# A change to a kernel

A Trainium2 kernel in raw Bass. Each change is traced through the code before it is run; then its result is given, and at the end why.

## The inputs

From the reference program:

~~~python
kernel_name = 'mk_vit_tower_d2_tok_img1024_r4_d8ce14'
~~~

The reference program's inputs, by name, type and shape:

~~~text
x: float32 [16, 3, 96, 96]
L0_tok_W_lin: float32 [256, 768]
L0_tok_b_lin: float32 [256]
L0_tok_class_token: float32 [1, 1, 256]
L0_tok_position_embeddings: float32 [1, 37, 256]
L0_attn_w_q: float32 [256, 1024]
L0_attn_w_k: float32 [256, 1024]
L0_attn_w_v: float32 [256, 1024]
L0_attn_w_o: float32 [1024, 256]
L0_attn_rel_bias_table: float32 [32, 16]
L0_ffn_router_w: float32 [7, 256]
L0_ffn_w_gate: float32 [7, 256, 1024]
L0_ffn_w_up: float32 [7, 256, 1024]
L0_ffn_w_down: float32 [7, 1024, 256]
L0_ffn_sw_gate: float32 [1, 256, 1024]
L0_ffn_sw_up: float32 [1, 256, 1024]
L0_ffn_sw_down: float32 [1, 1024, 256]
L1_attn_W_delta: float32 [256, 256]
L1_attn_b_delta: float32 [256]
L1_attn_W_value: float32 [256, 256]
L1_attn_b_value: float32 [256]
L1_ffn_W_r: float32 [256, 256]
L1_ffn_W_k: float32 [256, 256]
L1_ffn_W_v: float32 [256, 256]
L1_ffn_mu_r: float32 [256]
L1_ffn_mu_k: float32 [256]
~~~

## The kernel

This version passes the check below. Parts that the changes do not touch are left out, as marked.

~~~python
import math
from contextlib import ExitStack
import numpy as np
import concourse.bass as bass
from concourse import mybir
F32 = mybir.dt.float32
F32R = mybir.dt.float32r
ACT = mybir.ActivationFunctionType
ALU = mybir.AluOpType
AX = mybir.AxisListType
P = 128
B = 16
# ... lines 13 to 15 left out
T = NP + 1
N = B * T
# ... lines 18 to 21 left out
HEADS = 16
DH = 64
INNER = HEADS * DH
HP = INNER // P
# ... lines 26 to 28 left out
HID = 1024
# ... lines 30 to 32 left out
C = 2
NC = N // C
# ... lines 35 to 38 left out
VG = 5
NT = 640
TT = NT // P
TA = NC // P
T2 = 2 * T
RT = 64
QR = RT + T
VR = T2 + T
SC = 8 * T2
# ... lines 48 to 50 left out
W1 = KD * HID
BUCKETS = 32
EPS = 1e-5
MC = [(0, 0), (1, 0), (0, 1), (1, 1)]
PB_POS, PB_CLS, PB_BLIN, PB_BD, PB_BV, PB_MUR, PB_MUK, PB_WR = 0, 74, 76, 78, 80, 82, 84, 86
PB = PB_WR + KD * E
CB_OH, CB_ID, CB_TRI = 0, 100, 100 + P
# ... lines 58 to 66 left out
BACK = KH * C - FRONT
# ... lines 68 to 71 left out
def pat(a, off, *dims):
    return bass.AP(a.tensor, a.offset + off, [list(a.ap[0])] + [list(d) for d in dims])
def vit_tower(nc, blocks, par, const, table, w_q, w_k, w_v, w_o, w_gate, w_up, w_down, w_l1, out):
    ctx = ExitStack()
    with ctx:
        def sb(name, cols, dt=F32):
            return ctx.enter_context(nc.sbuf_tensor(name, [P, cols], dt))
        def sem(name):
            return ctx.enter_context(nc.semaphore(name))
        ws = sb("w_stage", 3 * W1)
        vreg = sb("v_region", PAIRS * INNER)
        hT = sb("hT", KD * N)
        xnf = sb("xn_f32", KD * NT)
        xc = sb("x_centred", KD * N)
        sq = sb("x_squared", KD * N)
        rstd = sb("rstd", N)
        eps = sb("eps", 1)
        qb = sb("q_buf", 2 * NT)
        kb = sb("k_buf", 2 * N)
# ... lines 91 to 97 stand in the diff
        ones = sb("ones_over_d", P)
        zero = sb("zeros", P)
        blank = sb("blank_rows", 2 * D)
        small = sb("small", 24)
        wh = sb("w_hi", 3 * W1, F32R)
        wl = sb("w_lo", 3 * W1, F32R)
        cr = sb("c_region", 2 * HP * N, F32R)
        xs = sb("xn_split", 2 * KD * NT, F32R)
        xh, xl = xs[:, 0:KD * NT], xs[:, KD * NT:2 * KD * NT]
        ps = ctx.enter_context(nc.psum_tensor("ps", [P, 8, 512], F32))
# ... lines 108 to 110 left out
        PW = KF * NPC * C
# ... lines 112 to 117 left out
        def patch_at(k, c):
            return slice((k * C + c) * NPC, (k * C + c + 1) * NPC)
        patch_h, patch_l = cr[:, 0:PW], cr[:, PW:2 * PW]
        v_all = vreg[:, :]
# ... lines 122 to 125 left out
        V_ROWS = (VR, VR, P, 3 * T + T - 2 * GIVEN, P)
# ... lines 127 to 129 left out
        def v_half(g, n):
            if V_PAIR[g] is None:
                return sq[0:V_ROWS[g], n * 512:(n + 1) * 512]
            o = V_PAIR[g] * INNER + n * 512
            return v_all[0:V_ROWS[g], o:o + 512]
        def v_tokens(g, k):
# ... lines 136 to 138 left out
            return (x[:, k * NT + V_FIRST[g] * T:k * NT + V_FIRST[g] * T + r] for x in (xh, xl))
        def v_rows_of(pair, r0, n):
            return v_all[r0:r0 + n, pair * INNER:(pair + 1) * INNER]
        ctx_h, ctx_l = cr[:, 0:HP * N], cr[:, HP * N:2 * HP * N]
# ... lines 143 to 186 left out
        ident = cb[:, CB_ID:CB_ID + P]
# ... lines 188 to 194 left out
        s = {n: sem(n) for n in (
# ... lines 196 to 199 left out
            "pt_mm pt_ev ctx_mm ctx_hi ctx_lo wo_mm "
# ... lines 201 to 208 left out
        d_late = [sem(f"d_late{i}") for i in range(C)]
        d_vm = [sem(f"d_vm{i}") for i in range(C)]
        d_w = [sem(f"d_w{i}") for i in range(3)]
        w_hi = [sem(f"w_hi{i}") for i in range(3)]
# ... lines 213 to 220 left out
        def bank(k, cols=512, off=0):
            return ps[:, k, off:off + cols]
# ... lines 223 to 230 left out
        def piece(a, n, rows=KH):
            if n == "dn":
                return a[:, 2 * W1:2 * W1 + rows * D]
            return pat(a[:], (n[0] == "u") * W1 + int(n[1]) * (HID // 2), [HID, KD], [1, HID // 2])
        def tokens(t):
            return min(P, N - t * P)
        def columns(a, p, h):
            return pat(a[:], p * W1 + h * (INNER // 2), [INNER, KD], [1, INNER // 2])
        def unit(u):
            return (u // KH, u % KH) if u < KH else (1, u - KH + KH * C - FRONT if u < FRONT else u - FRONT)
# ... lines 241 to 251 stand in the diff
            return 4 if n == 1 else 6
        def var_bank(L, c):
            if L == 1:
                return bank(6, NC, P * c)
            return bank((4 if L != 2 else 5) + 2 * c, NC)
        def mean_bank(L, c):
            if L == 2:
                return bank(4 + 2 * c, NC)
            if (L, c) == (0, 1):
                return bank(7, NC)
            return bank(6, NC, P) if L == 1 and c == 1 else bank(2 * c, NC)
        STEPS = [(L, c) for L in range(4) for c in range(C)]
# ... lines 264 to 271 left out
        def _(sp):
# ... lines 273 to 276 left out
            for i in range(C):
                r = slice(KF * FB + i * KF // C * NPC, KF * FB + (i + 1) * KF // C * NPC)
# ... lines 279 to 281 left out
            def gather_tokens(g, *pieces):
                at = 0
                for o, n in pieces:
                    sp.dma_start(pat(xv, 2 * KD * P * (g - 3) + at, [P, 2 * KD], [1, n]).bitcast(F32),
                                 pat(xs[:], o, [NT, 2 * KD], [1, n]).bitcast(F32)).then_inc(s["d_xv"], 16)
                    at += n
            def part(p):
                return ws[:, p * W1:(p + 1) * W1]
# ... lines 290 to 299 left out
            sp.wait_ge(s["gap_set"], 1)
# ... lines 301 to 307 left out
            sp.dma_start(part(2).rearrange("p (k n) -> p k n", k=HP), rows(w_o, HP)).then_inc(d_w[2], 16)
            def evicted(g):
                sp.wait_ge(s["v_ev_act"], g + 1)
                sp.wait_ge(s["v_ev_dve"], g + 1)
            def move(c, pair, to, rows):
                sp.dma_start(v_all[to:to + rows.shape[0], pair * INNER:(pair + 1) * INNER], rows).then_inc(d_vm[c], 16)
# ... lines 314 to 325 left out
            sp.wait_ge(s["gap_set"], 4)
# ... lines 327 to 358 left out
            sp.wait_ge(s["sc_ev"], 5)
            load("g0", 0)
            sp.wait_ge(s["sc_ev"], 6)
            fill_rows(1)
            sp.wait_ge(w_lo[1], 1)
            sp.wait_ge(s["sc_ev"], 7)
            load("u0", 0)
            sp.wait_ge(s["sc_ev"], 8)
            fill_rows(2)
            sp.wait_ge(s["sc_ev"], 9)
            load("g1", 0)
            sp.wait_ge(s["sc_ev"], 10)
            fill_rows(3)
            sp.wait_ge(s["sc_ev"], 11)
            load("u1", 0)
            sp.wait_ge(w_lo[2], 2)
            for i in range(2):
                sp.wait_ge(s["sc_ev"], 12 + 2 * i)
# ... lines 377 to 379 left out
            sp.wait_ge(s["sc_ev"], 15)
# ... lines 381 to 402 left out
            sp.dma_start(ws[:, 2 * W1 + KH // 2 * D:2 * W1 + KH // 2 * D + KD * D],
# ... lines 404 to 410 left out
            send(0, 1, 1)
            sp.wait_ge(s["out_ok"], 1)
            send(1, KD, 1)
            sp.wait_ge(s["d_out"], 16 * 3)
        @block.gpsimd
        def _(pool):
            g = nc.gpsimd
            g.memset(zero[:], 0.0).then_inc(s["const_set"], 1)
            g.memset(ones[:], 1.0 / D).then_inc(s["const_set"], 1)
            g.memset(eps[:], EPS).then_inc(s["const_set"], 1)
# ... lines 421 to 427 stand in the diff
            def half_low(n, e):
                pool.wait_ge(hi_e[n], e + 1)
                for k in range(KD):
                    o = W1 + k * HID + int(n[1]) * (HID // 2)
                    r = slice(o, o + HID // 2)
                    w = g.tensor_tensor(wl[:, r], ws[:, r], wh[:, r].bitcast(F32), ALU.subtract)
                w.then_inc(lo_e[n], 1)
            def down_low(e, rows=KH):
                pool.wait_ge(hi_e["dn"], e + 1)
                for k in range(0, rows, 2):
                    r = slice(2 * W1 + k * D, 2 * W1 + (k + 2) * D)
                    w = g.tensor_tensor(wl[:, r], ws[:, r], wh[:, r].bitcast(F32), ALU.subtract)
                w.then_inc(lo_e["dn"], 1)
            for p in (2, 1, 0):
                h = 0 if p == 2 else 1
                pool.wait_ge(w_hi[p], 2)
                if p == 1:
                    pool.wait_ge(s["ln_lo"], 2)
                for k in range(KD):
                    o = p * W1 + k * INNER + h * (INNER // 2)
# ... lines 448 to 470 stand in the diff
            for k in range(KD):
                if k == 1:
                    pool.wait_ge(s["gate_mul"], 1)
                r = slice(W1 + k * HID + HID // 2, W1 + (k + 1) * HID)
                w = g.tensor_tensor(wl[:, r], ws[:, r], wh[:, r].bitcast(F32), ALU.subtract)
            w.then_inc(lo_e["u1"], 1)
            pool.wait_ge(s["d_zero"], 80)
            for t in range(TT):
                pool.wait_ge(s["rows_set"], 1 if t < TA else 2)
                pool.wait_ge(s["xt_ok"], (1, 1, 2, 2, 3)[t])
# ... lines 481 to 505 left out
            with pool.Else():
                def dense_expert(e):
                    def weigh(u):
                        pool.wait_ge(s["gate_mul"], e * 16 + (u + 1 - BACK))
                        pool.wait_ge(s["hid_lo"], e * 16 + (u - 1 - BACK))
                        g.tensor_tensor(wprod_b[:, (u % 2) * NC:(u % 2 + 1) * NC],
                                        prod_b[:, (u % 2) * NC:(u % 2 + 1) * NC],
                                        cbe[:, (u // 8) * NC:(u // 8 + 1) * NC], ALU.mult).then_inc(s["weighted"], 1)
                    def low(u):
                        pool.wait_ge(s["hid_hi"], e * 16 + (u + 1 - BACK))
                        g.tensor_tensor(hid_l[:, (u % 4) * NC:(u % 4 + 1) * NC],
                                        wprod_b[:, (u % 2) * NC:(u % 2 + 1) * NC],
                                        hid_h[:, (u % 4) * NC:(u % 4 + 1) * NC].bitcast(F32),
                                        ALU.subtract).then_inc(s["hid_lo"], 1)
# ... lines 520 to 540 left out
            for c in range(C):
                for m in range(KD):
                    pool.wait_ge(s["ln_xn"], 8 + 2 * c + m)
                    g.tensor_scalar(pat(tmp[4], m * N + c * NC, [T, BC], [1, T]),
                                    pat(xnf[:], m * XW + c * BC * (T + 1), [T + 1, BC], [1, T]),
                                    small[:, 4 + m:5 + m], None, ALU.mult).then_inc(s["mixr_mul"], 1)
            for i, (m, c) in enumerate(MC[:3]):
                r = slice(m * N + c * NC, m * N + (c + 1) * NC)
                pool.wait_ge(s["gated"], i + 1)
                g.tensor_tensor(tmp[5][:, r], hT[:, r], tmp[2][:, r], ALU.add).then_inc(s["out0_ok"], 1)
        @block.scalar
        def _(act):
# ... lines 553 to 556 left out
            def output_high(i):
                r = slice(2 * W1 + i * W1 // 4, 2 * W1 + (i + 1) * W1 // 4)
                act.wait_ge(d_w[2], 32)
                a.activation(wh[:, r], ws[:, r], ACT.Copy).then_inc(w_hi[2], 1)
            def columns_high(p, h):
                act.wait_ge(d_w[p], 16)
                a.activation(columns(wh, p, h), columns(ws, p, h), ACT.Copy).then_inc(w_hi[p], 1)
            for k in range(FULL, KF):
                act.wait_ge(d_patch[k], 16)
                a.activation(wh[:, k * D:(k + 1) * D], wlin_s(k), ACT.Copy).then_inc(s["tok_hi"], 1)
                a.activation(patch_h[:, patch_at(k, 0)], patch_s(k, 0), ACT.Copy).then_inc(s["tok_hi"], 1)
            for k in range(FULL, KF):
                act.wait_ge(d_late[k // (KF // C)], 16)
                a.activation(patch_h[:, patch_at(k, 1)], patch_s(k, 1), ACT.Copy).then_inc(s["tok_hi"], 1)
# ... lines 571 to 580 left out
            def root(L, c):
                r = rstd[:, c * NC:(c + 1) * NC]
                act.wait_ge(s["ln_var"], 2 * L + c + 1)
                a.activation(r, var_bank(L, c), ACT.Ln, bias=eps[:, 0:1]).then_inc(s["ln_log"], 1)
                act.wait_ge(s["ln_log"], 2 * L + c + 1)
                a.activation(r, r, ACT.Exp, scale=-0.5).then_inc(s["ln_rs"], 1)
            def high(L, c):
                act.wait_ge(s["ln_xn"], 2 * L + c + 1)
                a.activation(chunk(xh[:], c, NT), chunk(xnf[:], c, NT), ACT.Copy).then_inc(s["ln_hi"], 1)
            def v_evac(g):
                act.wait_ge(s["v_mm"], 2 * g + 1)
                a.activation(v_half(g, 0), ps[0:V_ROWS[g], v_bank(g, 0), :], ACT.Copy).then_inc(s["v_ev_act"], 1)
# ... lines 593 to 602 left out
            v_evac(0)
# ... lines 604 to 606 left out
            v_evac(1)
            root(0, 1)
            high(0, 1)
            def q_evac(n):
                hp, c = n // 2, n % 2
                act.wait_ge(s["q_mm"], n + 1)
                if hp >= 2:
                    act.wait_ge(s["sc_mm"], 2 * hp - 2)
                a.activation(qb[:, (hp % 2) * NT + c * NC:(hp % 2) * NT + (c + 1) * NC], bank(qk_bank(n), NC),
                             ACT.Copy).then_inc(s["q_ev"], 1)
            def k_evac(n):
                hp, c = n // 2, n % 2
                act.wait_ge(s["k_mm"], n + 1)
                if hp >= 2:
                    act.wait_ge(s["sc_mm"], 2 * hp - 2)
                a.activation(kb[:, (hp % 2) * N + c * NC:(hp % 2) * N + (c + 1) * NC], bank(qk_bank(n) + 1, NC),
                             ACT.Copy).then_inc(s["k_ev"], 1)
# ... lines 624 to 654 stand in the diff
            def shared_down_high(i, done):
                h = slice(2 * W1 + i * W1 // 2, 2 * W1 + (i + 1) * W1 // 2)
                act.wait_ge(d_e["dn"], 32)
                a.activation(wh[:, h], ws[:, h], ACT.Copy).then_inc(done, 1)
            for n in ("g0", "u0", "u1", "g1"):
                piece_high(n, 0)
            square(1, 0)
            root(1, 0)
            high(1, 0)
            preload(ACT.Silu, 7)
# ... lines 665 to 673 left out
            def shared_high(u):
# ... lines 675 to 677 left out
                a.activation(hid_h[:, (u % 4) * NC:(u % 4 + 1) * NC], prod_b[:, (u % 2) * NC:(u % 2 + 1) * NC],
                             ACT.Copy).then_inc(s["hid_hi"], 1)
            def tokens_copy(i):
                n0, n1, b, o = XT[i]
                act.wait_ge(s["xt_mm"], i + 1)
                a.activation(xt_f[:, n0 * P:n1 * P], bank(b, (n1 - n0) * P, o), ACT.Copy).then_inc(s["xt_ok"], 1)
# ... lines 684 to 703 left out
            def weight_exponentials():
                act.wait_ge(s["rt_shift"], 1)
                a.activation(ex, ex, ACT.Exp).then_inc(s["rt_exp"], 1)
            def rows_high(e):
                act.wait_ge(s["xg_mm"], e)
                a.activation(xg(e)[0], turned(e), ACT.Copy).then_inc(s["g_xh"], 1)
# ... lines 710 to 719 left out
            def back_high(i):
                act.wait_ge(s["b_mul"], i + 1)
                a.activation(bh_h[:, i * NC:(i + 1) * NC], prod_k[:, (i % 2) * NC:(i % 2 + 1) * NC],
                             ACT.Copy).then_inc(s["b_hi"], 1)
# ... lines 724 to 735 left out
            def dense_expert(e):
                def high(u):
                    act.wait_ge(s["weighted"], e * 16 + (u - 13))
                    act.wait_ge(s["dn_mm"], e * 16 + (u - 3 - BACK))
                    a.activation(hid_h[:, (u % 4) * NC:(u % 4 + 1) * NC], wprod_b[:, (u % 2) * NC:(u % 2 + 1) * NC],
                                 ACT.Copy).then_inc(s["hid_hi"], 1)
# ... lines 742 to 747 left out
            with act.If(act.value_load(count_i[0:1, 0:1]) <= HELD):
                def gathered_expert(e):
# ... lines 750 to 754 left out
                    def high(i):
                        act.wait_ge(s["g_mul"], x * 4 + (i + 1))
                        a.activation(gh_h[:, i * G:(i + 1) * G], prod_g[:, (i % 2) * G:(i % 2 + 1) * G],
                                     ACT.Copy).then_inc(s["g_hi"], 1)
# ... lines 759 to 791 left out
                    a.activation(y_s[0:SP, o:o + D], bank(4, D)[0:SP, :], ACT.Copy).then_inc(s["y_ok"], 1)
# ... lines 793 to 829 left out
            def delta(c, m):
# ... lines 831 to 833 left out
                a.activation(tmp[0][:, r], bank(4 + i, NC), ACT.Sigmoid,
                             bias=pb[:, PB_BD + m:PB_BD + m + 1]).then_inc(s["ra_sig"], 1)
                act.wait_ge(s["ra_sig"], 2 * i + 1)
                a.activation(tmp[2][:, r], tmp[0][:, r], ACT.Copy, scale=-1.0, bias=1.0).then_inc(s["ra_sig"], 1)
            def previous(c, m):
                act.wait_ge(s["ln_xn"], 8 + 2 * c + m)
                a.activation(pat(tmp[1], m * N + c * NC, [T, BC], [1, T]),
                             pat(xnf[:], m * XW + c * BC * (T + 1), [T + 1, BC], [1, T]),
                             ACT.Copy, scale=small[:, 6 + m:7 + m]).then_inc(s["mix_mul"], 1)
# ... lines 843 to 878 left out
        def _(dve):
# ... lines 880 to 885 left out
            def sub(o, x, hi):
                return v.tensor_tensor(o, x, hi.bitcast(F32), ALU.subtract)
            def columns_low(p, h, ready):
                dve.wait_ge(w_hi[p], ready)
                sub(columns(wl, p, h), columns(ws, p, h), columns(wh, p, h)).then_inc(w_lo[p], 1)
            def patch_low(k, c, split):
                dve.wait_ge(s["tok_hi"], split)
                sub(patch_l[:, patch_at(k, c)], patch_s(k, c), patch_h[:, patch_at(k, c)]).then_inc(s["tok_lo"], 1)
            SPLIT0 = 2 * (KF - FULL)
            for k in range(FULL, KF):
                r = slice(k * D, (k + 1) * D)
                dve.wait_ge(s["tok_hi"], 2 * (k - FULL) + 1)
                sub(wl[:, r], wlin_s(k), wh[:, r]).then_inc(s["tok_lo"], 1)
# ... lines 899 to 904 left out
            def embedded(i):
                m, c = MC[i]
                dve.wait_ge(s["tok_mm"], i + 1)
                v.scalar_tensor_tensor(out=pat(hT[:], m * N + c * NC + 1, [T, BC], [1, NP]),
# ... lines 909 to 911 left out
                                       op0=ALU.add, op1=ALU.add).then_inc(s["h_ready"], 1)
            def centre(L, c):
                dve.wait_ge(s["ln_mean"], 2 * L + c + 1)
                if (L, c) in FINE:
                    for m in range(KD):
                        v.tensor_tensor(rows_of(xc, c, m), rows_of(hT, c, m), mean_bank(L, c),
                                        ALU.subtract).then_inc(s["ln_xc"], 1)
                else:
                    v.tensor_tensor(chunk(xc[:], c), chunk(hT[:], c), pat(mean_bank(L, c), 0, [0, KD], [1, NC]),
                                    ALU.subtract).then_inc(s["ln_xc"], 1)
            def normal(L, c):
                dve.wait_ge(s["ln_rs"], 2 * L + c + 1)
                if (L, c) in FINE:
                    for m in range(KD):
                        v.tensor_tensor(xnf[:, m * NT + c * NC:m * NT + (c + 1) * NC], rows_of(xc, c, m),
                                        rstd[:, c * NC:(c + 1) * NC], ALU.mult).then_inc(s["ln_xn"], 1)
                else:
                    v.tensor_tensor(chunk(xnf[:], c, NT), chunk(xc[:], c), pat(rstd[:], c * NC, [0, KD], [1, NC]),
                                    ALU.mult).then_inc(s["ln_xn"], 1)
            def low(L, c):
                dve.wait_ge(s["ln_hi"], 2 * L + c + 1)
                sub(chunk(xl[:], c, NT), chunk(xnf[:], c, NT), chunk(xh[:], c, NT)).then_inc(s["ln_lo"], 1)
            def v_evac(g):
                dve.wait_ge(s["v_mm"], 2 * g + 2)
                v.tensor_copy(v_half(g, 1), ps[0:V_ROWS[g], v_bank(g, 1), :]).then_inc(s["v_ev_dve"], 1)
# ... lines 937 to 949 left out
            low(0, 0)
            columns_low(1, 0, 1)
            centre(0, 1)
            columns_low(0, 0, 1)
            v_evac(0)
            normal(0, 1)
            v_evac(1)
            low(0, 1)
            dve.wait_ge(s["d_const"], 16)
            v.memset(sel, 0.0).then_inc(s["sel_set"], 1)
# ... lines 960 to 995 stand in the diff
            def add_attention(i):
                m, c = MC[i]
                r = slice(m * N + c * NC, m * N + (c + 1) * NC)
                dve.wait_ge(s["wo_mm"], i + 1)
                v.tensor_tensor(hT[:, r], hT[:, r], bank(6 - 2 * c + m, NC), ALU.add).then_inc(s["h_ready"], 1)
            def shared_down_low(i, ready, done):
                h = slice(2 * W1 + i * W1 // 2, 2 * W1 + (i + 1) * W1 // 2)
                dve.wait_ge(ready, 1)
                sub(wl[:, h], ws[:, h], wh[:, h]).then_inc(done, 1)
            add_attention(0)
# ... lines 1006 to 1012 left out
            gt, eq = sreg[:, 1800:2045], sreg[:, 2045:2290]
# ... lines 1014 to 1016 left out
            def shared_low(u):
# ... lines 1018 to 1021 left out
                sub(hid_l[:, r], prod_b[:, (u % 2) * NC:(u % 2 + 1) * NC], hid_h[:, r]).then_inc(s["hid_lo"], 1)
# ... lines 1023 to 1025 left out
            def rank_experts(t0, t1):
# ... lines 1027 to 1032 left out
                link(v.tensor_tensor(pat(eq, 0, *three), pat(eq, 0, *three),
                                     pat(cb[:], CB_TRI, [0, n], [E, E], [1, E]), ALU.mult))
                link(v.tensor_tensor(gt[:, 0:n * 49], gt[:, 0:n * 49], eq[:, 0:n * 49], ALU.add))
                link(v.tensor_reduce(rank[:, r], pat(gt, 0, [E, n * E], [1, E]), AX.X, ALU.add))
                link(v.tensor_scalar(selm[:, r], rank[:, r], 1.5, None, ALU.is_lt))
                v.tensor_tensor(pat(sel, t0 * 8, [8, n], [1, E]), pat(selm, t0 * E, [E, n], [1, E]),
                                pat(rcb, RB_REAL + t0, [1, n], [0, E]), ALU.mult).then_inc(s["sel_set"], 1)
            def shift_logits():
                link(v.tensor_reduce(mx5, pat(lg, 0, [8, TT], [1, E]), AX.X, ALU.max))
                v.tensor_tensor(pat(ex, 0, [E, TT], [1, E]), pat(lg, 0, [8, TT], [1, E]),
                                pat(mx5, 0, [1, TT], [0, E]), ALU.subtract).then_inc(s["rt_shift"], 1)
            def token_weights():
# ... lines 1045 to 1049 left out
                v.tensor_tensor(pat(comb, 0, [8, TT], [1, E]), pat(ex, 0, [E, TT], [1, E]),
                                pat(sm5, 0, [1, TT], [0, E]), ALU.mult).then_inc(s["comb_set"], 1)
# ... lines 1052 to 1087 left out
            def add_shared(i, done):
                m, c = MC[i]
                r = slice(m * N + c * NC, m * N + (c + 1) * NC)
                v.tensor_tensor(hT[:, r], hT[:, r], bank(4 + i, NC), ALU.add).then_inc(done, 1)
# ... lines 1092 to 1094 left out
            for u in range(FRONT):
# ... lines 1096 to 1100 left out
                v.tensor_tensor(prod_b[:, r], silu_b[:, r], bank(2 * (u % 2) + 1, NC),
                                ALU.mult).then_inc(s["gate_mul"], 1)
# ... lines 1103 to 1137 left out
            def back_mul(i):
# ... lines 1139 to 1143 left out
                v.tensor_tensor(prod_k[:, r], silu_k[:, r], bank(2 * (i % 2) + 1, NC), ALU.mult).then_inc(s["b_mul"], 1)
# ... lines 1145 to 1148 left out
            def weigh(t):
# ... lines 1150 to 1152 left out
                v.scalar_tensor_tensor(out=back0[0:n, o:o + D], in0=back0[0:n, o:o + D],
                                       scalar=tok_w[0:n, t:t + 1], in1=back1[0:n, o:o + D],
                                       op0=ALU.mult, op1=ALU.add).then_inc(s["mixed"], 1)
# ... lines 1156 to 1162 left out
            def dense_expert(e):
                for u in range(16):
# ... lines 1165 to 1167 left out
                    v.tensor_tensor(prod_b[:, r], silu_b[:, r], bank(2 * (u % 2) + 1, NC),
                                    ALU.mult).then_inc(s["gate_mul"], 1)
            link(v.tensor_scalar(small[:, 4:8], pb[:, PB_MUR:PB_MUR + 4], -1.0, 1.0, ALU.mult, ALU.add))
            linked = chain[0]
            with dve.If(dve.value_load(count_i[0:1, 0:1]) <= HELD):
# ... lines 1173 to 1188 left out
                def gathered_expert(e):
                    x, final = e - 1, e == E
                    def gate(i):
                        dve.wait_ge(s["g_silu"], x * 4 + (i + 1))
                        v.tensor_tensor(pat(prod_g, (i % 2) * G, [SLOTS, 2], [1, SLOTS]),
                                        pat(silu_g, (i % 2) * G, [SLOTS, 2], [1, SLOTS]),
                                        pat(bank(2 * (i % 2)), SLOTS, [512, 2], [1, SLOTS]),
                                        ALU.mult).then_inc(s["g_mul"], 1)
# ... lines 1197 to 1217 left out
                    if final:
                        v.tensor_reduce(slot_w, pat(sq[:], 0, [N, ST], [1, N]), AX.X, ALU.add).then_inc(s["slot_ok"], 1)
# ... lines 1220 to 1224 left out
                    if final:
                        dve.wait_ge(s["slot_ok"], 2)
                        for st in range(ST):
                            dve.wait_ge(s["yw_hi"], st + 1)
                            r = slice(st * D, (st + 1) * D)
                            v.scalar_tensor_tensor(out=yw_l[0:SP, r], in0=bank(4 + st, D)[0:SP, :],
                                                   scalar=slot_w[0:SP, st:st + 1],
                                                   in1=yw_h[0:SP, r].bitcast(F32), op0=ALU.mult,
                                                   op1=ALU.subtract).then_inc(s["yw_lo"], 1)
# ... lines 1234 to 1249 left out
                def add_merged(m, c):
                    r = slice(m * N + c * NC, m * N + (c + 1) * NC)
                    v.tensor_tensor(hT[:, r], hT[:, r], bank(4 + 2 * c + m, NC), ALU.add).then_inc(s["h_ready"], 1)
# ... lines 1253 to 1271 left out
            with dve.Else():
# ... lines 1273 to 1286 left out
                with dve.Fori(2, NX) as e:
# ... lines 1288 to 1290 left out
                    sub(piece(wl, "dn"), piece(ws, "dn"), piece(wh, "dn")).then_inc(lo_e["dn"], 1)
# ... lines 1292 to 1319 left out
            def add_state(c, m, scanned):
                r = slice(m * N + c * NC, m * N + (c + 1) * NC)
                dve.wait_ge(s["dve_chain"], scanned)
                v.tensor_tensor(hT[:, r], hT[:, r], tmp[3][:, r], ALU.add).then_inc(s["h_ready"], 1)
            def normal_spread(c):
                dve.wait_ge(s["ln_rs"], 7 + c)
                for m in range(KD):
                    v.tensor_tensor(pat(xnf[:], m * XW + c * BC * (T + 1) + 1, [T + 1, BC], [1, T]),
                                    pat(xc[:], m * N + c * NC, [T, BC], [1, T]),
                                    pat(rstd[:], c * NC, [T, BC], [1, T]), ALU.mult).then_inc(s["ln_xn"], 1)
            def mix(c, k, m):
# ... lines 1331 to 1333 left out
                v.scalar_tensor_tensor(out=pat(tmp[2 + k], m * N + c * NC, [T, BC], [1, T]),
# ... lines 1335 to 1337 left out
                                       op0=ALU.mult, op1=ALU.add).then_inc(s["mix_ok"], 1)
            def relu_square(c):
                dve.wait_ge(s["k_relu"], c + 1)
                dve.wait_ge(s["mix_ok"], 4 * c + 4)
                v.tensor_tensor(chunk(tmp[4], c), chunk(tmp[1], c), chunk(tmp[1], c), ALU.mult).then_inc(s["k_sq"], 1)
# ... lines 1343 to 1366 left out
            for i, (m, c) in enumerate(MC):
# ... lines 1368 to 1373 left out
                else:
                    link(w)
                    v.tensor_tensor(tmp[5][:, r], hT[:, r], tmp[2][:, r], ALU.add).then_inc(s["out_ok"], 1)
        @block.tensor
        def _(pe):
            mm = nc.tensor.matmul
# ... lines 1380 to 1438 left out
            def value(g, n):
                if g >= 2:
                    pe.wait_ge(s["v_ev_act"] if n == 0 else s["v_ev_dve"], g)
                for k in range(KD):
                    x_h, x_l = v_tokens(g, k)
                    w_ = slice(2 * W1 + k * INNER + n * 512, 2 * W1 + k * INNER + (n + 1) * 512)
                    w = three(ps[0:V_ROWS[g], v_bank(g, n), :], x_h, x_l, wh[:, w_], wl[:, w_], k == 0, k == KD - 1)
                w.then_inc(s["v_mm"], 1)
# ... lines 1447 to 1452 left out
            value(0, 1)
            pe.wait_ge(s["up_lo"], 1)
            value(1, 0)
            variance(0, 1)
            value(1, 1)
            pe.wait_ge(s["bias_ev"], 1)
            pe.wait_ge(s["d_const"], 16)
            def project(hp, c, j):
                n = 2 * hp + c
                if n >= 2:
                    pe.wait_ge(s["q_ev"] if j == 0 else s["k_ev"], n)
                if n == HP:
                    pe.wait_ge(s["up_lo"], 3)
                for k in range(KD):
                    w_ = slice(j * W1 + k * INNER + hp * P, j * W1 + k * INNER + (hp + 1) * P)
                    x_ = slice(k * NT + c * NC, k * NT + (c + 1) * NC)
                    w = three(bank(qk_bank(n) + j, NC), wh[:, w_], wl[:, w_], xh[:, x_], xl[:, x_], k == 0, k == KD - 1)
                w.then_inc(s["q_mm"] if j == 0 else s["k_mm"], 1)
            pe.wait_ge(w_lo[0], 1)
            pe.wait_ge(w_lo[1], 1)
            for c in range(C):
                pe.wait_ge(s["ln_lo"], c + 1)
                pe.wait_ge(s["ln_rs"], 2)
                for j in range(2):
                    project(0, c, j)
            def output(m, c, k0, k1):
                for k in range(k0, k1):
                    w_ = slice(2 * W1 + k * D + m * P, 2 * W1 + k * D + (m + 1) * P)
                    x_ = slice(k * N + c * NC, k * N + (c + 1) * NC)
                    w = three(bank(6 - 2 * c + m, NC), wh[:, w_], wl[:, w_], ctx_h[:, x_], ctx_l[:, x_],
                              k == 0, k == HP - 1)
                if k1 == HP:
# ... lines 1485 to 1559 stand in the diff
            output(1, 1, 1, HP)
            def gate_up(e, u):
                shared = isinstance(e, int) and e == 0
                c, j = unit(u) if shared else (u // KH, u % KH)
                if not (shared and u < 2):
                    pe.wait_ge(s["gate_mul"], u - 1 if shared else e * 16 + (u - 1 - BACK))
                for q in range(2):
                    for k in range(KD):
                        w_ = slice(q * W1 + k * HID + j * P, q * W1 + k * HID + (j + 1) * P)
                        x_ = slice(k * NT + c * NC, k * NT + (c + 1) * NC)
                        w = three(bank(2 * (u % 2) + q, NC), wh[:, w_], wl[:, w_], xh[:, x_], xl[:, x_],
                                  k == 0, k == KD - 1)
                w.then_inc(s["gu_mm"], 1)
            def down(e, u, first=False):
# ... lines 1574 to 1577 left out
                for m in range(KD):
                    w_ = slice(2 * W1 + j * D + m * P, 2 * W1 + j * D + (m + 1) * P)
# ... lines 1580 to 1582 left out
            def logits(t0, t1, normed):
                pe.wait_ge(s["ln_xn"], normed)
                for t in range(t0, t1):
                    for k in range(KD):
                        w = mm(bank(route_bank(t), E, LG0 + t * 8), xnf[:, k * NT + t * P:k * NT + (t + 1) * P],
                               pb[:, PB_WR + k * E:PB_WR + (k + 1) * E], start=(k == 0), stop=(k == KD - 1))
                w.then_inc(s["rt_mm"], 1)
            def turn_tokens(i):
# ... lines 1591 to 1595 left out
                for n in range(n0, n1):
                    t, k = n // KD, n % KD
                    w = nc.tensor.transpose(bank(b, P, o + (n - n0) * P),
                                            xnf[:, k * NT + t * P:k * NT + (t + 1) * P], ident)
# ... lines 1600 to 1701 left out
            def gate(c, w_i, m):
# ... lines 1703 to 1705 left out
                full(bank(i + 4 * (w_i == 0), NC), w_i, m, xnf, c * NC, NT, ready=6 if c else None).then_inc(s["ra_mm"], 1)
            def project(c, w_i, x, mixed):
                pe.wait_ge(s["mix_ok"], mixed)
                for m in range(KD):
                    b = KD * c + m + (4 if w_i == 2 else 0)
                    full(bank(b, NC), w_i, m, x, c * NC, N).then_inc(s["rk_mm"], 1)
# ... lines 1712 to 1839 left out
            with pe.Else():
# ... lines 1841 to 1856 left out
                for i in range(KD):
                    mm(bank(4 + i, P), zero[:], ident, start=False, stop=True).then_inc(s["moe_mm"], 1)
# ... lines 1859 to 1864 left out
def bucket_onehot():
    rp = np.arange(100) - (T - 1)
    half, exact = BUCKETS // 2, BUCKETS // 4
# ... lines 1868 to 1920 left out
~~~

## The check

Each version is built for the chip and then run in the instruction-level simulator with its race detector on. The run must end, and the outputs must be finite and agree with the reference within bounds. A version can fail by a data race, a semaphore race, a deadlock, NaN or inf, wrong values, a read of memory that it has not written, or a refusal by the build. The simulator fills memory that was never written with NaN and refuses most reads of bytes that still belong to an earlier tile.

## Change 1, to the kernel above

~~~diff
--- before.py
+++ after.py
@@ -91,7 +91,7 @@
         sreg = sb("s_region", 3072)
         ptb = sb("probs_T", 2 * 592)
         bias = sb("bias_pair", HEADS * T)
-        stat = sb("softmax_stats", 3 * 3 * 8)
+        stat = sb("softmax_stats", 4 * 3 * 8)
         pb = sb("params", PB)
         cb = sb("consts", CB)
         tb = sb("bias_table", HEADS)
@@ -241,11 +241,14 @@
         def image(half, j, b, a):
             return 8 * half + 4 * j + 2 * b + a
         def tiles8(t):
-            return pat(sreg[0:QR, :], (t % 3) * SC, [T2, 8], [1, T])
+            return pat(sreg[0:QR, :], (t % 4) * SC, [T2, 8], [1, T])
         def context_of(a, hp, c):
             return pat(a, hp * N + c * NC, [4 * T, 2], [2 * T, 2], [1, 2 * T])
-        def context_banks():
-            return pat(ps[:, 4, :], 0, [2 * T, 2], [512, 2], [1, 2 * T])
+        def context_at(u):
+            return (0, 0) if u == 2 * HP - 1 else (4, u % 2 * 4 * T)
+        def context_banks(u):
+            b, o = context_at(u)
+            return pat(ps[:, b, :], o, [2 * T, 2], [512, 2], [1, 2 * T])
         def v_bank(g, n):
             return 2 * g + n if g < 2 else 2 + n
         def qk_bank(n):
@@ -421,7 +424,7 @@
             for a in (xnf, xh, xl):
                 g.memset(pat(a[:], N, [NT, KD], [1, NT - N]).bitcast(F32), 0.0).then_inc(s["pad_set"], 1)
             g.memset(bias[0:QR, :], 0.0).then_inc(s["gap_set"], 1)
-            g.memset(sreg[0:QR, 0:3 * SC], 0.0).then_inc(s["gap_set"], 1)
+            g.memset(sreg[0:QR, 0:4 * SC], 0.0).then_inc(s["gap_set"], 1)
             g.memset(blank[0:SP, :], 0.0).then_inc(s["const_set"], 1)
             for pair in (PPC + 1, PPC + 2):
                 g.memset(v_all[0:VR, pair * INNER:(pair + 1) * INNER], 0.0).then_inc(s["gap_set"], 1)
@@ -448,23 +451,24 @@
                     r = slice(o, o + INNER // 2)
                     w = g.tensor_tensor(wl[:, r], ws[:, r], wh[:, r].bitcast(F32), ALU.subtract)
                 w.then_inc(s["up_lo"], 1)
-            for t in range(2 * HP + 1):
-                if t < 2 * HP:
-                    pool.wait_ge(s["maxed"], t + 1)
-                    sc = tiles8(t)
-                    g.tensor_tensor(sc, sc, pat(stat[0:QR, :], (t % 3) * 24, [1, 8], [0, T]),
-                                    ALU.subtract).then_inc(s["shifted"], 1)
-                if t >= 1:
-                    u = t - 1
-                    pool.wait_ge(s["recip"], u + 1)
-                    sc = tiles8(u)
-                    g.tensor_tensor(sc, sc, pat(stat[0:QR, :], (u % 3) * 24 + 16, [1, 8], [0, T]),
-                                    ALU.mult).then_inc(s["normed"], 1)
-                if 4 <= t < 8:
-                    r = slice(2 * W1 + (t - 4) * W1 // 4, 2 * W1 + (t - 3) * W1 // 4)
-                    pool.wait_ge(w_hi[2], t - 1)
+            def shift_scores(t):
+                pool.wait_ge(s["maxed"], t + 1)
+                g.tensor_tensor(tiles8(t), tiles8(t), pat(stat[0:QR, :], (t % 4) * 24, [1, 8], [0, T]),
+                                ALU.subtract).then_inc(s["shifted"], 1)
+            def normalise_scores(t):
+                pool.wait_ge(s["recip"], t + 1)
+                g.tensor_tensor(tiles8(t), tiles8(t), pat(stat[0:QR, :], (t % 4) * 24 + 16, [1, 8], [0, T]),
+                                ALU.mult).then_inc(s["normed"], 1)
+            for p in range(HP):
+                shift_scores(2 * p)
+                shift_scores(2 * p + 1)
+                normalise_scores(2 * p)
+                normalise_scores(2 * p + 1)
+                if 2 <= p < 6:
+                    r = slice(2 * W1 + (p - 2) * W1 // 4, 2 * W1 + (p - 1) * W1 // 4)
+                    pool.wait_ge(w_hi[2], p + 1)
                     w = g.tensor_tensor(wl[:, r], ws[:, r], wh[:, r].bitcast(F32), ALU.subtract)
-                    if t == 7:
+                    if p == 5:
                         w.then_inc(w_lo[2], 1)
             half_low("u0", 0)
             pool.wait_ge(hi_e["u1"], 1)
@@ -624,31 +628,41 @@
             for n in range(2):
                 q_evac(n)
                 k_evac(n)
-            for t in range(2 * HP + 2):
-                if t >= 2:
-                    v = t - 2
-                    act.wait_ge(s["pt_mm"], v + 1)
-                    if v >= 2:
-                        act.wait_ge(s["ctx_mm"], v - 1)
-                    a.activation(pat(ptb[0:VR, :], (v % 2) * NC, [T, 8], [1, T]),
-                                 pat(ps[0:VR, 2, :], 0, [RT, 8], [1, T]), ACT.Copy).then_inc(s["pt_ev"], 1)
-                if t == 1:
-                    v_evac(4)
-                if t + 2 < 2 * HP:
-                    q_evac(t + 2)
-                    k_evac(t + 2)
-                if t < 2 * HP:
-                    act.wait_ge(s["shifted"], t + 1)
-                    a.activation(tiles8(t), tiles8(t), ACT.Exp).then_inc(s["expd"], 1)
-                if t == 0:
-                    v_evac(2)
-                    v_evac(3)
-                if t >= 2:
-                    act.wait_ge(s["ctx_mm"], v + 1)
-                    hp, c = v // 2, v % 2
-                    a.activation(context_of(ctx_h, hp, c), context_banks(), ACT.Copy).then_inc(s["ctx_hi"], 1)
-                if 3 <= t < 7:
-                    output_high(t - 3)
+            def turned_probs(u):
+                act.wait_ge(s["pt_mm"], u + 1)
+                if u >= 2:
+                    act.wait_ge(s["ctx_mm"], u - 1)
+                a.activation(pat(ptb[0:VR, :], (u % 2) * NC, [T, 8], [1, T]),
+                             pat(ps[0:VR, 2 + u % 2, :], 0, [RT, 8], [1, T]), ACT.Copy).then_inc(s["pt_ev"], 1)
+            def exponentials(t):
+                act.wait_ge(s["shifted"], t + 1)
+                a.activation(tiles8(t), tiles8(t), ACT.Exp).then_inc(s["expd"], 1)
+            def context_high(u):
+                act.wait_ge(s["ctx_mm"], u + 1 if u >= 2 * HP - 2 else u // 2 * 2 + 2)
+                a.activation(context_of(ctx_h, u // 2, u % 2), context_banks(u), ACT.Copy).then_inc(s["ctx_hi"], 1)
+            q_evac(2)
+            exponentials(0)
+            k_evac(2)
+            exponentials(1)
+            v_evac(2)
+            v_evac(3)
+            q_evac(3)
+            k_evac(3)
+            v_evac(4)
+            for p in range(1, HP + 1):
+                turned_probs(2 * p - 2)
+                turned_probs(2 * p - 1)
+                for t in (2 * p, 2 * p + 1):
+                    if p + 1 < HP:
+                        q_evac(t + 2)
+                    if p < HP:
+                        exponentials(t)
+                    if p + 1 < HP:
+                        k_evac(t + 2)
+                if 2 <= p < 6:
+                    output_high(p - 2)
+                context_high(2 * p - 2)
+                context_high(2 * p - 1)
             def piece_high(n, e, rows=KH):
                 act.wait_ge(d_e[n], e * 16 + (32 if n == "dn" else 16))
                 a.activation(piece(wh, n, rows), piece(ws, n, rows), ACT.Copy).then_inc(hi_e[n], 1)
@@ -960,36 +974,42 @@
             dve.wait_ge(s["sel_set"], 1)
             dve.wait_ge(s["d_bias"], 32)
             dve.wait_ge(s["gap_set"], 2)
-            for t in range(2 * HP + 3):
-                if t < 2 * HP:
-                    hp = t // 2
-                    dve.wait_ge(s["sc_mm"], t + 1)
-                    if t >= 3:
-                        dve.wait_ge(s["pt_mm"], t - 2)
-                    v.tensor_tensor(pat(sreg[0:QR, :], (t % 3) * SC, [4 * T2, 2], [T2, 4], [1, T]),
-                                    pat(ps[0:QR, 0, :], 0, [512, 2], [T, 4], [1, T]),
-                                    pat(bias[0:QR, :], 2 * hp * T, [T, 2], [0, 4], [1, T]),
-                                    ALU.add).then_inc(s["sc_ev"], 1)
-                    dve.wait_ge(s["sc_ev"], t + 1)
-                    v.tensor_reduce(stat[0:QR, (t % 3) * 24:(t % 3) * 24 + 8], tiles8(t),
-                                    AX.X, ALU.max).then_inc(s["maxed"], 1)
-                if t >= 3:
-                    u = t - 3
-                    hp, c = u // 2, u % 2
-                    dve.wait_ge(s["ctx_hi"], u + 1)
-                    sub(context_of(ctx_l, hp, c), context_banks(), context_of(ctx_h, hp, c)).then_inc(s["ctx_lo"], 1)
-                if 1 <= t <= 2 * HP:
-                    u = t - 1
-                    sm, rc = (stat[0:QR, (u % 3) * 24 + 8 * k:(u % 3) * 24 + 8 * k + 8] for k in (1, 2))
-                    dve.wait_ge(s["expd"], u + 1)
-                    v.tensor_reduce(sm, tiles8(u), AX.X, ALU.add).then_inc(s["summed"], 1)
-                    dve.wait_ge(s["summed"], u + 1)
-                    v.reciprocal(rc, sm).then_inc(s["recip"], 1)
-                if t == 0:
-                    v_evac(2)
-                    v_evac(3)
-                if t == 1:
-                    v_evac(4)
+            def add_bias(t):
+                dve.wait_ge(s["sc_mm"], t // 2 * 2 + 2)
+                if t >= 4:
+                    dve.wait_ge(s["pt_mm"], t - 3)
+                v.tensor_tensor(pat(sreg[0:QR, :], (t % 4) * SC, [4 * T2, 2], [T2, 4], [1, T]),
+                                pat(ps[0:QR, 0, :], t % 2 * 4 * T, [512, 2], [T, 4], [1, T]),
+                                pat(bias[0:QR, :], t // 2 * 2 * T, [T, 2], [0, 4], [1, T]),
+                                ALU.add).then_inc(s["sc_ev"], 1)
+            def largest(t):
+                dve.wait_ge(s["sc_ev"], t + 1)
+                v.tensor_reduce(stat[0:QR, (t % 4) * 24:(t % 4) * 24 + 8], tiles8(t),
+                                AX.X, ALU.max).then_inc(s["maxed"], 1)
+            def context_low(u):
+                hp, c = u // 2, u % 2
+                dve.wait_ge(s["ctx_hi"], u + 1)
+                sub(context_of(ctx_l, hp, c), context_banks(u), context_of(ctx_h, hp, c)).then_inc(s["ctx_lo"], 1)
+            def sums(t):
+                sm, rc = (stat[0:QR, (t % 4) * 24 + 8 * k:(t % 4) * 24 + 8 * k + 8] for k in (1, 2))
+                dve.wait_ge(s["expd"], t + 1)
+                v.tensor_reduce(sm, tiles8(t), AX.X, ALU.add).then_inc(s["summed"], 1)
+                dve.wait_ge(s["summed"], t + 1)
+                v.reciprocal(rc, sm).then_inc(s["recip"], 1)
+            for p in range(HP + 2):
+                if p < HP:
+                    for t in (2 * p, 2 * p + 1):
+                        add_bias(t)
+                        largest(t)
+                if p >= 2:
+                    context_low(2 * p - 4)
+                    context_low(2 * p - 3)
+                if p < HP:
+                    sums(2 * p)
+                    sums(2 * p + 1)
+                if p == 0:
+                    for g in (2, 3, 4):
+                        v_evac(g)
             def piece_low(n, e):
                 dve.wait_ge(hi_e[n], e + 1)
                 sub(piece(wl, n), piece(ws, n), piece(wh, n)).then_inc(lo_e[n], 1)
@@ -1485,75 +1505,98 @@
                     w.then_inc(s["wo_mm"], 1)
             pe.wait_ge(s["v_ev_act"], 1)
             pe.wait_ge(s["v_ev_dve"], 1)
-            for t in range(2 * HP + 2):
-                if t < 2 * HP:
-                    hp, half = t // 2, t % 2
-                    pe.wait_ge(s["q_ev"], t + 1)
-                    pe.wait_ge(s["k_ev"], t + 1)
-                    if t >= 1:
-                        pe.wait_ge(s["sc_ev"], t)
-                    for jb in range(4):
-                        for a_, hd in ((0, 0), (0, 1), (1, 0), (1, 1)):
-                            i = image(half, jb // 2, jb % 2, a_)
-                            r = slice(64 * hd, 64 * hd + 64)
-                            w = mm(ps[RT * a_:RT * a_ + T, hd, jb * T:(jb + 1) * T],
-                                   qb[r, (hp % 2) * NT + i * T:(hp % 2) * NT + (i + 1) * T],
-                                   kb[r, (hp % 2) * N + i * T:(hp % 2) * N + (i + 1) * T],
-                                   start=True, stop=True)
-                    w.then_inc(s["sc_mm"], 1)
-                if t >= 2:
-                    u = t - 2
-                    pe.wait_ge(s["normed"], u + 1)
-                    if u == 0:
-                        pe.wait_ge(s["v_ev_act"], VG)
-                        pe.wait_ge(s["v_ev_dve"], VG)
-                    if u >= 1:
-                        pe.wait_ge(s["pt_ev"], u)
-                    for g in range(4):
-                        o = (u % 3) * SC + g * 2 * T2
-                        w = nc.tensor.transpose(ps[0:VR, 2, g * 2 * RT:g * 2 * RT + QR],
-                                                sreg[0:QR, o:o + VR], ident[0:QR, 0:QR])
-                    w.then_inc(s["pt_mm"], 1)
-                if t + 2 < 2 * HP:
-                    if t == 1:
-                        for n in range(2):
-                            value(4, n)
-                    project(t // 2 + 1, t % 2, 0)
-                    project(t // 2 + 1, t % 2, 1)
-                    if t == 0:
+            def scores(t):
+                hp, half = t // 2, t % 2
+                pe.wait_ge(s["q_ev"], t + 1)
+                pe.wait_ge(s["k_ev"], t + 1)
+                if half == 0 and t:
+                    pe.wait_ge(s["sc_ev"], t)
+                for jb in range(4):
+                    for a_, hd in ((0, 0), (0, 1), (1, 0), (1, 1)):
+                        i = image(half, jb // 2, jb % 2, a_)
+                        r = slice(64 * hd, 64 * hd + 64)
+                        o = (4 * half + jb) * T
+                        w = mm(ps[RT * a_:RT * a_ + T, hd, o:o + T],
+                               qb[r, (hp % 2) * NT + i * T:(hp % 2) * NT + (i + 1) * T],
+                               kb[r, (hp % 2) * N + i * T:(hp % 2) * N + (i + 1) * T],
+                               start=True, stop=True)
+                w.then_inc(s["sc_mm"], 1)
+            def turn_probs(u):
+                pe.wait_ge(s["normed"], u + 1)
+                if u == 0:
+                    pe.wait_ge(s["v_ev_act"], VG)
+                    pe.wait_ge(s["v_ev_dve"], VG)
+                if u >= 2:
+                    pe.wait_ge(s["pt_ev"], u - 1)
+                for g in range(4):
+                    o = (u % 4) * SC + g * 2 * T2
+                    w = nc.tensor.transpose(ps[0:VR, 2 + u % 2, g * 2 * RT:g * 2 * RT + QR],
+                                            sreg[0:QR, o:o + VR], ident[0:QR, 0:QR])
+                w.then_inc(s["pt_mm"], 1)
+            def contexts(u):
+                hp, half = u // 2, u % 2
+                pe.wait_ge(s["pt_ev"], u + 1)
+                if u < C:
+                    pe.wait_ge(d_vm[u], (64, 96)[u])
+                if half == 0 and u:
+                    pe.wait_ge(s["ctx_lo"], u)
+                if u == 2 * HP - 1:
+                    pe.wait_ge(s["sc_ev"], 2 * HP)
+                b0, o0 = context_at(u)
+                for j, a_ in ((0, 0), (0, 1), (1, 0), (1, 1)):
+                    vo = (4 * half + 2 * j + a_) * INNER + hp * P
+                    for b, hd in ((0, 0), (0, 1), (1, 0), (1, 1)):
+                        po = (u % 2) * NC + (2 * hd + j) * T2 + a_ * T
+                        k_ = slice(RT * b, RT * b + T + b * (T2 - RT))
+                        o = o0 + (2 * j + a_) * T
+                        w = mm(ps[64 * hd:64 * hd + 64, b0 + b, o:o + T],
+                               v_all[k_, vo + hd * DH:vo + (hd + 1) * DH],
+                               ptb[k_, po:po + T], start=True, stop=True)
+                w.then_inc(s["ctx_mm"], 1)
+            for p in range(HP):
+                scores(2 * p)
+                scores(2 * p + 1)
+                if p >= 1:
+                    turn_probs(2 * p - 2)
+                    turn_probs(2 * p - 1)
+                if p + 1 < HP:
+                    project(p + 1, 0, 0)
+                    project(p + 1, 0, 1)
+                    if p == 0:
                         for g in (2, 3):
                             if g == 3:
                                 pe.wait_ge(s["d_xv"], 80)
                             for n in range(2):
                                 value(g, n)
+                    project(p + 1, 1, 0)
+                    project(p + 1, 1, 1)
+                    if p == 0:
+                        for n in range(2):
+                            value(4, n)
                 else:
-                    m, late = t % 2, t >= 2 * HP
-                    pe.wait_ge(s["q_ev"] if m == 0 else s["k_ev"], 2 * HP)
+                    pe.wait_ge(s["q_ev"], 2 * HP)
+                    pe.wait_ge(s["k_ev"], 2 * HP)
                     pe.wait_ge(w_lo[2], 2)
-                    pe.wait_ge(s["ctx_lo"], 2 * HP - 3 if late else 2 * HP - 7)
-                    output(m, 0, *((4, HP - 1) if late else (0, 4)))
-                if t >= 2:
-                    hp, half = u // 2, u % 2
-                    pe.wait_ge(s["pt_ev"], u + 1)
-                    if u < C:
-                        pe.wait_ge(d_vm[u], (64, 96)[u])
-                    if u >= 1:
-                        pe.wait_ge(s["ctx_lo"], u)
-                    for j, a_ in ((0, 0), (0, 1), (1, 0), (1, 1)):
-                        vo = (4 * half + 2 * j + a_) * INNER + hp * P
-                        for b, hd in ((0, 0), (0, 1), (1, 0), (1, 1)):
-                            po = (u % 2) * NC + (2 * hd + j) * T2 + a_ * T
-                            k_ = slice(RT * b, RT * b + T + b * (T2 - RT))
-                            w = mm(ps[64 * hd:64 * hd + 64, 4 + b, (2 * j + a_) * T:(2 * j + a_ + 1) * T],
-                                   v_all[k_, vo + hd * DH:vo + (hd + 1) * DH],
-                                   ptb[k_, po:po + T], start=True, stop=True)
-                    w.then_inc(s["ctx_mm"], 1)
+                    pe.wait_ge(s["ctx_lo"], 2 * HP - 9)
+                    output(0, 0, 0, 4)
+                    output(1, 0, 0, 4)
+                if p >= 1:
+                    contexts(2 * p - 2)
+                    contexts(2 * p - 1)
+            turn_probs(2 * HP - 2)
+            output(0, 0, 4, HP - 2)
+            turn_probs(2 * HP - 1)
+            pe.wait_ge(s["ctx_lo"], 2 * HP - 3)
+            output(0, 0, HP - 2, HP - 1)
+            contexts(2 * HP - 2)
+            output(1, 0, 4, HP - 1)
+            contexts(2 * HP - 1)
             pe.wait_ge(s["ctx_lo"], 2 * HP - 1)
             output(0, 0, HP - 1, HP)
             output(1, 0, HP - 1, HP)
-            pe.wait_ge(s["ctx_lo"], 2 * HP)
             output(0, 1, 0, HP // 2)
             mean(1, 0)
+            pe.wait_ge(s["ctx_lo"], 2 * HP)
             output(0, 1, HP // 2, HP)
             output(1, 1, 0, 1)
             variance(1, 0)
~~~

### Trace

1. Hunks in order.
- `stat`: 72 to 96 columns.
- `tiles8`: four slots of `sreg` instead of three. `context_at`/`context_banks(u)`: contexts at bank 4/5, column 0 or 4T by parity; u=15 goes to banks 0/1.
- GpSimd memset: `0:4 * SC`.
- GpSimd loop: pairs; `maxed`, `recip`, `shifted`, `normed`, `w_hi[2]`, `w_lo[2]`.
- ScalarE: pairs; transposed probabilities read from bank `2 + u % 2`; `q_ev`, `k_ev`, `expd`, `pt_ev`, `ctx_hi`.
- VectorE: pairs; `sc_ev`, `maxed`, `summed`, `recip`, `ctx_lo`.
- TensorE: both halves of the scores side by side in banks 0/1, two transpose banks, a new tail.

2. Sizes. `2 * 592` for `ptb` together with `NT = 640` fits T=37: N=592, NC=296, T2=74, QR=101, VR=111, SC=592. Four slots end at 2368 of 3072. Slot 3's last transpose reads 1776+444 to +555, inside the slot. The memset zeroes the gaps of slot 3, so the wider `o:o + VR` window reads no NaN. `stat` slot 3 ends at 96. SBUF grows by 96 bytes per partition; the total cannot be formed.

3. Does slot 3 (1776..2367) hit another user of `sreg`? `gt` (1800:2045) and `eq` (2045:2290) lie in it. VectorE writes them after `add_attention(0)`, which waits on `wo_mm`. That increment is on a matmul issued after `turn_probs(15)`, and the Trainium skill's TensorE page says matmuls complete in program order. Slot 3's last reader is therefore finished. Where `sel`, zeroed before attention, lies is in left-out lines, as are any early users of those columns.

4. Scores. Half 0 fills columns 0..147 of banks 0/1 and half 1 fills 148..295. Can VectorE read bank 0 while TensorE writes half 1? `add_bias` waits `sc_mm` for `t // 2 * 2 + 2`, so for t=0 it waits for 2, both halves. `scores(2)` waits `sc_ev` 2, and `scores(3)` follows it on the queue. Both directions are ordered. Before `scores(0)`, value group 0 in those banks is covered by `v_ev_act`/`v_ev_dve` 1.

5. `sreg` and `stat` slot reuse. `add_bias(4)` waits `pt_mm` 1, which is u=0 transposed, itself behind `normed` 1; t=15 waits 12, u=11. The old readers of both buffers are done.

6. First trip for deadlock. TensorE: scores 0 and 1, project n=2 (needs `q_ev` 2), values 2 and 3, project n=3 (needs `q_ev` 3), value 4. ScalarE: `q_evac(2)`, exp 0, `k_evac(2)`, exp 1, `v_evac(2)`, `v_evac(3)`, `q_evac(3)`, `k_evac(3)`, `v_evac(4)`. Exp 0 needs only shift 0, which comes from `maxed` 1. VectorE runs its sums (`expd` 1, 2) before `v_evac(2)`, and ScalarE issues exp 1 before its own `v_evac(2)`. `value(3, 1)` needs `v_ev_dve` 3, which VectorE gives without needing n=3. No cycle.

7. Transposes. Value groups 2..4 also use banks 2/3. `turn_probs(0)` waits both eviction counts at VG=5, and `turn_probs(1)` is behind it. From u=2, `pt_ev` u-1 means u-2 left the same bank. `ptb`: `turned_probs(u)` waits `ctx_mm` u-1, so contexts(u-2) has read that half.

8. Middle trip, p=2. TensorE: scores 4, 5 (`q_ev` 6, `sc_ev` 4); transposes 2, 3 (`normed` 4, which comes from GpSimd's p=1); project 6 and 7; contexts 2, 3 (`ctx_lo` 2). VectorE gives those after biases 4 and 5, which need `sc_mm` 6 and `pt_mm` 2, both issued earlier. ScalarE: transposes 2, 3; then `q_evac(6)`, exp 4, `k_evac(6)`, `q_evac(7)`, exp 5, `k_evac(7)`; `output_high(0)`; contexts 2, 3. GpSimd at p=2 waits `w_hi[2]` 3, which ScalarE gives after exp 5, and shift 5 precedes that wait. The trip runs through.

9. `wh` part 2 is rewritten by `output_high(0)`. Is value 4 done with it? ScalarE has waited `pt_mm` 4 by then, and value 4 precedes those transposes on TensorE. GpSimd writes `wl` only behind `w_hi[2]`. At p=5 it raises `w_lo[2]`, as t=7 did before.

10. Contexts in banks 4/5. `contexts(2p - 2)` waits `ctx_lo` 2p-2, so the whole old pair is read. `context_high(u)` waits for both of the pair, so TensorE never writes under ScalarE. For u=14 the wait is 15, and contexts(15) is in banks 0/1 instead, behind `sc_ev` 16.

11. Suspicion: two readers of one bank. For p=8, VectorE's `context_low(12)` needs only `ctx_hi` 13, while ScalarE may be in `context_high(13)`, also in banks 4/5 at columns 148 up. The old order excluded this. The Trainium skill's PSUM page counts ScalarE-read against VectorE-read on one bank and quadrant as a collision on the chip. The bytes are disjoint and both accesses are reads, so there is no value hazard by ordering. Whether the checker counts two reads is not shown. This stays open as the main risk.

12. Tail counts. `output(m, 0, 0, 4)` needs u=0,2,4,6, so 7 = 2·8-9. Heads 4..5 need `ctx_lo` 11, and contexts(12) waited 12. Head 6 needs 13, which is waited. Head 7 needs 15, which is waited. Banks 6/7 are free of projections by `q_ev`/`k_ev` 16. `output(0, 1, 0, 4)` starts in bank 4 at `ctx_lo` 15, when u=14 is read out; its inputs are u up to 7. Heads 4..7 of half 1 wait 16.

13. `mean(1, 0)` now stands before the `ctx_lo` 16 wait, and `mean_bank(1, 0)` is bank 0, columns 0..295, where contexts(15) lie. Does it overwrite them? Its input is hT after `add_attention(0)`, which VectorE issues after `context_low(15)`; VectorE is strict FIFO, and `context_low(15)` waited `ctx_hi` 16. Any `h_ready` wait that makes the mean correct also covers bank 0. The body of `mean` is left out.

14. Last trips. Transposes 14, 15 need `normed` 16 and `pt_ev` 14. Contexts 14, 15 need `pt_ev` 16, given in ScalarE's p=8, and `ctx_lo` 14, given in VectorE's p=8. VectorE's p=9 consumes the last pair. SP's `sc_ev` waits still reach 15, and its `w_lo[2]` 2 wait depends on nothing behind SP. q and k slots: `q_evac(n)` waits `sc_mm` 2hp-2, unchanged. Everything ends.

15. Weighing. Every reuse of a slot or bank by a writer has a closing wait, and the pair order shows no cycle. The riskiest new access is contexts(15) in bank 0 ahead of `mean(1, 0)`, closed by the FIFO order of `context_low(15)` before `add_attention(0)`. What remains is the read-read sharing of banks 4/5 and the unseen place of `sel`. The forecast is a pass, with a PSUM bank conflict as the next likeliest outcome.

Verdict before the run: it passes the check (chance of passing: 70 in 100).

### Result

The version failed with a data race.

~~~text
PsumBankConflict: PSUM bank conflict (core 0): DVE READ(ps) and the earlier Activation READ(ps) both use PSUM bank 4, partitions 0-31, and nothing orders them: the earlier instruction is Activation instruction #51 and engine DVE is only synchronized with Activation instructions through #50.
Prior Instruction I-835 : ACT Activation wait:S[ctx_mm]>=2 out=[dt.float32r@c_region_set+296:[[9472, 128], [1, 296]]] in=[dt.float32@ps_set+2196:[[4096, 128], [74, 2], [512, 2], [1, 74]], 0, 1, 0] func=ActivationFunctionType.Copy  update:S[ctx_hi]++1
Current Instruction I-1856 : DVE TensorTensor wait:S[ctx_hi]>=1 out=[dt.float32r@c_region_set+4736:[[9472, 128], [1, 296]]] in=[dt.float32@ps_set+2048:[[4096, 128], [74, 2], [512, 2], [1, 74]], dt.float32@c_region_set:[[9472, 128], [1, 296]]] op=AluOpType.subtract  update:S[ctx_lo]++1
~~~

## Trying a fix

Step 11 found this fault, naming u=12 and 13; the message shows it at u=0 and 1. DVE's read of `ps_set+2048` waits `ctx_hi` 1, hence Activation #50. Activation #51 reads `ps_set+2196`, 148 columns on, in bank 4. `context_low` must wait for the pair's second `ctx_hi` wherever banks are shared.

~~~diff
--- before.py
+++ after.py
@@ -989,5 +989,5 @@
             def context_low(u):
                 hp, c = u // 2, u % 2
-                dve.wait_ge(s["ctx_hi"], u + 1)
+                dve.wait_ge(s["ctx_hi"], u + 1 if u >= 2 * HP - 2 else u // 2 * 2 + 2)
                 sub(context_of(ctx_l, hp, c), context_banks(u), context_of(ctx_h, hp, c)).then_inc(s["ctx_lo"], 1)
             def sums(t):
~~~

For u up to 13 VectorE reads banks 4 and 5 only after both ScalarE copies; the next pair's copies wait for contexts behind both `ctx_lo` increments. ScalarE needs nothing from VectorE between its two copies, so the longer wait closes no cycle. u=14 and 15 lie in different banks and keep single counts. No space is added. The left-out place of `sel` and body of `mean` remain the risk of a hidden second fault. Chance of passing: 85 in 100.

The patched version passed the check.

The pass confirms that this one wait cures the reported conflict, and the run shows no second fault behind it; the patched version was not run on a chip. It gives up only the overlap of `context_low(2p)` with `context_high(2p + 1)` up to u=13. The pair order, the four slots and the two transpose banks stay. No other printed place needs the same mend.

## Why change 1 failed

The Trainium skill's PSUM page decides the case: two engines on one bank and quadrant at the same time collide even when both read, and even at disjoint columns. By that page, colliding readers mostly get wrong data on a chip; whether these two would overlap there was not run. Before the change, contexts of u+1 waited `ctx_lo` u+1, so no second ScalarE copy could start before VectorE had finished `context_low`'s subtraction of u.

The trace in hindsight. Step 11 met the fault and discounted it while leaving it open as the main risk: "both accesses are reads, so there is no value hazard by ordering". The page that it cited says that colliding readers mostly get wrong data, so disjoint bytes were no comfort. "Whether the checker counts two reads is not shown" was no ground for a pass either, since the chip rule was already at hand.

Step 15 looked for closing waits only for reuse "by a writer". It listed "the read-read sharing of banks 4/5" as remaining, yet called contexts(15) in bank 0 the riskiest new access and forecast a pass; both judgements were wrong. Setting `u + 1` in `context_low` against `u // 2 * 2 + 2` in `context_high`, with `context_at(u)` placing both halves of every pair but the last in banks 4 and 5, shows the gap before any run.

Step 10 ordered TensorE against the two readers, which holds, but not the readers against each other.

To carry over. When a change puts two results side by side in one PSUM bank, check each pair of different engines that access that bank in the same 32-partition quadrant, reads against reads included, and see that waits keep their accesses there from overlapping in time.
